# A change to a kernel

A Trainium2 kernel in raw Bass. Each change is traced through the code before it is run; then its result is given, and at the end why.

## The inputs

The reference program's inputs, by name, type and shape:

~~~text
x: float32 [3125, 128]
src: int32 [100000]
dst: int32 [100000]
L0_gnn_Wl0: float32 [128, 256]
L0_gnn_bl0: float32 [256]
L0_gnn_Wr0: float32 [128, 256]
L0_gnn_Wl1: float32 [256, 128]
L0_gnn_bl1: float32 [128]
L0_gnn_Wr1: float32 [256, 128]
L0_gnn_scale0: float32 []
L0_gnn_scale1: float32 []
L1_gnn_in_W: float32 [128, 128]
L1_gnn_in_b: float32 [128]
L1_gnn_dn_W: float32 [3, 128, 128]
L1_gnn_dn_b: float32 [3, 128]
L1_gnn_dn_g: float32 [3, 128]
L1_gnn_dn_beta: float32 [3, 128]
L1_gnn_pool_w: float32 [3, 128]
L1_gnn_bot_W: float32 [128, 128]
L1_gnn_bot_b: float32 [128]
L1_gnn_up_W: float32 [3, 256, 128]
L1_gnn_up_b: float32 [3, 128]
L1_gnn_up_g: float32 [3, 128]
L1_gnn_up_beta: float32 [3, 128]
L1_gnn_out_W: float32 [128, 128]
L1_gnn_out_b: float32 [128]
~~~

## The kernel

This version passes the check below. Parts that the changes do not touch are left out, as marked.

~~~python
from contextlib import ExitStack
import concourse.bass as bass
from concourse import mybir
ALU = mybir.AluOpType
ACT = mybir.ActivationFunctionType
AX = mybir.AxisListType
F32 = mybir.dt.float32
F16 = mybir.dt.float16
BF16 = mybir.dt.bfloat16
FP8 = mybir.dt.float8e4
I32 = mybir.dt.int32
U32 = mybir.dt.uint32
P = 128
NODES, FEAT, EDGES = 3125, 128, 100000
TILES = -(-NODES // P)
TAIL = NODES - (TILES - 1) * P
PAD = TILES * P
BLOCKS = 7
BLOCK = 448
COLS = BLOCKS * BLOCK
assert NODES <= COLS <= PAD
WIN = 8
WINDOWS = COLS // WIN
SLOTS = 384
CHUNKS = SLOTS // P
GRAIN = 32
ROWS = (EDGES - SLOTS) // GRAIN + 1
GROUPS = 4
KEYS = TILES * WIN
CHUNK_DESTS = ((0, 6), (0, WIN), (5, WIN))
LATE_WINDOWS = (NODES - 1) // WIN
BATCH = 8
BATCHES = WINDOWS // BATCH
PAIRS = WINDOWS // 2
BATCH_PAIRS = BATCH // 2
HOT_STEPS = 1 + CHUNKS
BUILD_BANKS = 6
COUNT = 0.125
MOST = 15 * COUNT
BLOCK_BATCHES = BLOCK // (BATCH * WIN)
FIRST_SUMS = 6
SUMS_PER_PAIR = 2
CHECKS = -(-BATCHES // 2)
CHECK_LAG = BATCH_PAIRS * BLOCK_BATCHES + 4
EP, EC = 125, 800
DMA = 16
GEN_STEPS = EC + TILES
SUMS = [("agg", 0), ("agg", 1), ("agg", 2), ("deg", 0), ("agg", 3), ("agg", 4), ("deg", 1), ("agg", 5), ("deg", 2),
        ("agg", 6), ("deg", 3)] + [("agg", u) for u in range(7, 12)]
LEVEL_NODES = (NODES, NODES // 2, NODES // 4, NODES // 8)
CONVS = (("in", 0, 0, 1, None), ("dn", 0, 1, 1, 0), ("dn", 1, 2, 1, 1), ("dn", 2, 3, 1, 2), ("bot", 3, 4, 1, None),
         ("up", 2, 5, 2, 0), ("up", 1, 7, 2, 1), ("up", 0, 9, 2, 2), ("out", 0, 11, 1, None))
W_SLOTS = 12
POOLED = (2, 3, 4)
UNSCALED = (1, 5)
FIRST_UNIT = 3
V_IN_B, V_DN_B, V_DN_G, V_DN_BETA, V_POOL, V_BOT_B, V_UP_B, V_UP_G, V_UP_BETA, V_OUT_B = 0, 1, 4, 7, 10, 13, 14, 17, 20, 23
V_ROWS = 24
HALF = 12 * P
UNIT_SCALE = 8192.0
RSQRT_MAGIC = 1597463007.0
GROUPS4 = [(t, min(4, TILES - t)) for t in range(0, TILES, 4)]
GROUPS2 = [(t, min(2, TILES - t)) for t in range(0, TILES, 2)]
TANH_CLAMP = 7.99881172180175781
BELOW_1 = 1.0 - 2.0 ** -24
TANH_P = (-2.76076847742355e-16, 2.00018790482477e-13, -8.60467152213735e-11, 5.12229709037114e-08,
          1.48572235717979e-05, 6.37261928875436e-04, 4.89352455891786e-03)
TANH_Q = (1.19825839466702e-06, 1.18534705686654e-04, 2.26843463243900e-03, 4.89352518554385e-03)
FAN = 16
WHOLE_STEPS = (4096, 256, 16, 1)
INDEX_STEPS = WHOLE_STEPS[1:]
def score_keys(level):
    return [(2 * level + half, WHOLE_STEPS) for half in range(2)]
def tie_keys(level):
    return [k for lv in range(level - 1, -1, -1) for k in score_keys(lv)] + [(6, INDEX_STEPS)]
def gnn_kernel(nc, a, out):
    with ExitStack() as ctx:
        def sb(name, shape, dt):
            return ctx.enter_context(nc.sbuf_tensor(name, shape, dt))
        def sem(name):
            return ctx.enter_context(nc.semaphore(name))
        def dram(name, shape, dt):
            return nc.dram_tensor(name, shape, dt, kind="Internal").ap()
        last_row = dram("last_row", (EDGES // GRAIN,), F32)
        src_table = dram("src_table", (ROWS, SLOTS), I32)
        dst_table = dram("dst_table", (ROWS, SLOTS), I32)
        dk_dram = dram("dk_dram", (4, 2 * TILES, P), F32)
        xs_dram = dram("xs_dram", (3, P, PAD), F32)
        gen_table = {n: dram(f"gen_table{n}", (PAD, n), F16) for n in (256, 512)}
        adj = sb("adj", [P, TILES * PAD], FP8)
        region1 = sb("region1", [P, 6400], F32)
        region2 = sb("region2", [P, 6400], F32)
        region3 = sb("region3", [P, 6400], F32)
        ident = sb("ident", [P, P], F32)
        iota_lo = sb("iota_lo", [P, P, 2], BF16)
        iota_key = sb("iota_key", [P, KEYS, 2], BF16)
        win_base = sb("win_base", [P, GROUPS], F32)
        row_f = sb("row_f", [P, GROUPS], F32)
        row_i = sb("row_i", [P, GROUPS], U32)
        uncovered = sb("uncovered", [P, 2 * GROUPS], F32)
        chunk2_dest = sb("chunk2_dest", [P, GROUPS], F32)
        parts = sb("parts", [P, 6400], F32)
        nodebuf = sb("nodebuf", [P, PAD], F32)
        weights = sb("weights", [P, W_SLOTS, P], F32)
        scales = sb("scales", [P, 2], F32)
        vec_rows = sb("vec_rows", [V_ROWS, P], F32)
        vecs = sb("vecs", [P, V_ROWS], F32)
# ... lines 108 to 111 left out
        bn = sb("bn", [P, 10], F32)
        block_sums = sb("block_sums", [P, BLOCKS], F32)
        tiny = sb("tiny", [P, 12, TILES], F32)
        dcol = sb("dcol", [P, 4, 2, TILES], F32)
# ... lines 116 to 139 left out
        def halves(level):
            return (0, HALF), (HALF, NODES if level == 0 else COLS)
        def tiles(ap):
            return ap.rearrange("p (t f) -> p t f", t=TILES)
        def per_node(col, n=FEAT):
            return col.rearrange("p (t o) -> p t o", o=1).broadcast_to((P, TILES, n))
# ... lines 146 to 164 left out
        d_all = region1[:, PAD:PAD + COLS]
        k_all = region3[:, 0:COLS]
        abs_w = parts[:, 3200:3200 + W_SLOTS * P].rearrange("p (s f) -> p s f", s=W_SLOTS)
        diag_fits = region1[:, 4800:4800 + 7 * P].rearrange("p (n f) -> p n f", n=7)
# ... lines 169 to 171 left out
        last_all = region1[:, 1024:1024 + EDGES // GRAIN]
        compared = region2[:, 0:EDGES // GRAIN]
        edge_src = region2[:, 3200:3200 + GROUPS * SLOTS].bitcast(I32).rearrange("p (g s) -> p g s", g=GROUPS)
        edge_dst = region2[:, 4800:4800 + GROUPS * SLOTS].bitcast(I32).rearrange("p (g s) -> p g s", g=GROUPS)
        work = [region1[:, 4352 + SLOTS * k:4352 + SLOTS * (k + 1)] for k in range(4)]
        lo_rows = region2[:, 0:GROUPS * SLOTS].rearrange("p (g s) -> p g s", g=GROUPS)
        key_rows = region2[:, 1600:1600 + GROUPS * SLOTS].rearrange("p (g s) -> p g s", g=GROUPS)
        by_edge = region1[:, 0:CHUNKS * 512].bitcast(BF16).rearrange("p (k b c w) -> p k b c w", k=2, c=CHUNKS, w=BATCH)
        hot_lo = region3[:, 0:2 * CHUNKS * BATCH * 64].bitcast(BF16).rearrange(
            "p (r c j n i) -> p r c j n i", r=2, c=CHUNKS, j=BATCH_PAIRS, i=2)
        hot_key = region1[:, 1600:1600 + 2 * CHUNKS * BATCH * KEYS // 2].bitcast(BF16).rearrange(
            "p (r c j n i) -> p r c j n i", r=2, c=CHUNKS, j=BATCH_PAIRS, i=2)
        loops = region3[:, 3100:3100 + P]
        excess_junk = parts[:, 3200:3200 + TILES * BATCH * WIN].bitcast(BF16).rearrange("p (t n) -> p t n", t=TILES)
        adj_words = adj[:, :].bitcast(U32).rearrange("p (t n) -> p t n", t=TILES)
        psum = ctx.enter_context(nc.psum_tensor("psum", [P, 8, 512], F32))
        edges_in = sem("edges_in")
        table_in = sem("table_in")
        last_picked = sem("last_picked")
        last_out = sem("last_out")
        last_back = sem("last_back")
        pool_step = sem("pool_step")
        consts_ready = sem("consts_ready")
        rows_known = sem("rows_known")
        gathered = [sem(f"gathered{g}") for g in range(GROUPS)]
        keyed = sem("keyed")
        turned = sem("turned")
        by_edge_ready = sem("by_edge_ready")
        dve_step = sem("dve_step")
        hot_ready = sem("hot_ready")
        pair_done = sem("pair_done")
        bank_free = sem("bank_free")
        loops_ready = sem("loops_ready")
        excess_ready = sem("excess_ready")
        sums0_done = sem("sums0_done")
        sums0_out = sem("sums0_out")
        adj_placed = sem("adj_placed")
        adj_ready = sem("adj_ready")
        pads_zeroed = sem("pads_zeroed")
        x_in = sem("x_in")
        weights_in = sem("weights_in")
        vec_turned = sem("vec_turned")
        abs_ready = sem("abs_ready")
        bound_ready = sem("bound_ready")
        diag_ready = sem("diag_ready")
        row_ready = sem("row_ready")
        centered = sem("centered")
        squared = sem("squared")
        h0_ready = sem("h0_ready")
        h0_squared = sem("h0_squared")
# ... lines 222 to 280 left out
        gen_table_out = sem("gen_table_out")
        gen_ids_in = sem("gen_ids_in")
        gen_rows_in = [sem(f"gen_rows_in{n}") for n in range(len(SUMS))]
        gen_ids_ready = sem("gen_ids_ready")
        gen_hot_ready = sem("gen_hot_ready")
        gen_used = sem("gen_used")
        gen_summed = sem("gen_summed")
        gen_degrees_back = sem("gen_degrees_back")
        block = ctx.enter_context(nc.Block())
        N_WEIGHTS = 15
        def chunk_keys(pair):
            return [(0 if pair >= LATE_WINDOWS // 2 else j0 * TILES, j1 * TILES) for j0, j1 in CHUNK_DESTS]
        loop_parts = [sum(-(-(c + 1) * BLOCK // P) - c * BLOCK // P for c in range(b + 1)) for b in range(BLOCKS)]
        def row_of(vector):
            return vector.rearrange("(o n) -> o n", o=1)
        def load_x(eng, signal):
            whole = (TILES - 1) * P
            eng.dma_start(nodebuf[:, 0:whole].rearrange("p (t f) -> p t f", f=FEAT),
                          a["x"][0:whole, :].rearrange("(t p) f -> p t f", p=P)).then_inc(signal, DMA)
            eng.dma_start(nodebuf[0:TAIL, whole:PAD], a["x"][whole:NODES, :]).then_inc(signal, DMA)
        @block.sync
        def _(sp):
            sp.dma_start(dst_in, a["dst"].rearrange("(p c) -> p c", p=EP)).then_inc(edges_in, DMA)
            sp.wait_ge(last_picked, 1)
            sp.dma_start(last_row.rearrange("(p c) -> p c", p=EP), last_in).then_inc(last_out, DMA)
# ... lines 306 to 315 left out
            for i, (kind, level, slot, slots, norm) in enumerate(CONVS):
# ... lines 317 to 325 left out
                if i == 0 or CONVS[i - 1][1] != level:
                    if i == 0:
                        sp.wait_ge(proj_done, 2 * TILES)
                    sp.wait_ge(blocks_out, BLOCKS * (FIRST_UNIT + i))
                    sp.dma_start(d_all, row[0:1, 0:COLS].broadcast_to((P, COLS))).then_inc(db_in, DMA)
                    if level > 0:
# ... lines 332 to 343 left out
        def _(pool):
            pool.memset(ident[:], 0.0).then_inc(pool_step, 1)
            pool.wait_ge(pool_step, 1)
            pool.affine_select(out=ident[:], in_=ident[:], compare_op=ALU.not_equal, fill=1.0, base=0,
                               pattern=[[-1, P]], channel_multiplier=1).then_inc(consts_ready, 1)
            pool.iota(win_base[:], pattern=[[P * WIN, GROUPS]], base=0, channel_multiplier=WIN,
                      allow_small_or_imprecise_dtypes=True).then_inc(consts_ready, 1)
            pool.iota(iota_lo[:], pattern=[[1, P], [0, 2]], base=0, channel_multiplier=0,
                      allow_small_or_imprecise_dtypes=True).then_inc(consts_ready, 1)
            pool.iota(iota_key[:], pattern=[[1, KEYS], [0, 2]], base=0, channel_multiplier=0,
                      allow_small_or_imprecise_dtypes=True).then_inc(consts_ready, 1)
            pool.memset(ones[:], 1.0).then_inc(consts_ready, 1)
            pool.memset(below_full[:], -MOST).then_inc(consts_ready, 1)
            for n, step in enumerate(WHOLE_STEPS):
                pool.iota(steps_iota[:, n, :], pattern=[[step, FAN]], base=-sum(WHOLE_STEPS[:n]), channel_multiplier=0,
                          allow_small_or_imprecise_dtypes=True).then_inc(consts_ready, 1)
            pool.iota(keys[:, 6, :], pattern=[[-P, TILES]], base=4095, channel_multiplier=-1,
                      allow_small_or_imprecise_dtypes=True).then_inc(consts_ready, 1)
            pool.memset(adj_words[:, :, COLS // 4:PAD // 4], 0).then_inc(adj_placed, 1)
            pool.wait_ge(rows_known, 1)
            pool.wait_ge(table_in, 4 * DMA)
            for g in range(GROUPS):
                for rows, table in ((edge_src, src_table), (edge_dst, dst_table)):
                    pool.indirect_dma_start(out=rows[:, g, :], out_offset=None, in_=table,
                                            in_offset=bass.IndirectOffsetOnAxis(ap=row_i[:, g:g + 1], axis=0)
                                            ).then_inc(gathered[g], DMA)
            pool.wait_ge(loops_ready, 1)
            for b in range(BLOCKS):
                pool.wait_ge(bank_free, BUILD_BANKS + BATCH_PAIRS * BLOCK_BATCHES * (b + 1))
                for t in range(b * BLOCK // P, -(-(b + 1) * BLOCK // P)):
                    c0, c1 = max(t * P, b * BLOCK), min((t + 1) * P, (b + 1) * BLOCK)
                    diag = adj[:, t * PAD + c0:t * PAD + c1]
                    pool.tensor_tensor(diag, diag, loops[:, c0 - t * P:c1 - t * P], ALU.add, saturate=False).then_inc(adj_ready, 1)
            pool.wait_ge(flag_ready, 1)
            general = pool.value_load(flag[0:1, 0:1], min_val=0, max_val=1)
            with pool.If(general > 0):
                pool.wait_ge(sums0_out, BLOCKS)
                pool.iota(gen_cols, pattern=[[1, COLS]], base=0, channel_multiplier=0,
                          allow_small_or_imprecise_dtypes=True).then_inc(gen_const, 1)
                pool.iota(gen_nodes, pattern=[[P, TILES]], base=0, channel_multiplier=1,
                          allow_small_or_imprecise_dtypes=True).then_inc(gen_const, 1)
                pool.memset(gen_kept[:, :, P:2 * P], 0.0).then_inc(gen_const, 1)
                pool.wait_ge(gen_const, 3)
                for ids, edges in ((gen_all_src, a["src"]), (gen_all_dst, a["dst"])):
                    pool.dma_start(ids[0:EP, :], edges.rearrange("(p c) -> p c", p=EP)).then_inc(gen_ids_in, DMA)
                pool.wait_ge(gen_ids_in, 2 * DMA)
                tables = 0
                for n, (what, which) in enumerate(SUMS):
# ... lines 392 to 413 left out
                    def self_loops(t):
                        pool.tensor_scalar(gen_hot, gen_cols, gen_nodes[:, t:t + 1], COUNT, ALU.is_equal, ALU.mult).then_inc(gen_hot_ready, 1)
                    self_loops(0)
                    with pool.Fori(0, EC) as c:
# ... lines 418 to 432 left out
        def _(dve):
            steps = [0]
            def step(ins):
                ins.then_inc(dve_step, 1)
                steps[0] += 1
                dve.wait_ge(dve_step, steps[0])
            def rsqrt(to, of, half):
                v = nc.vector
                step(v.tensor_scalar(half.bitcast(I32), of.bitcast(I32), 1, None, ALU.logical_shift_right))
                step(v.tensor_scalar(to.bitcast(I32), half.bitcast(I32), -1.0, RSQRT_MAGIC, ALU.mult, ALU.add))
                for _ in range(3):
                    step(v.tensor_tensor(half, to, to, ALU.mult))
                    step(v.scalar_tensor_tensor(half, half, -0.5, of, ALU.mult, ALU.mult))
                    step(v.scalar_tensor_tensor(to, half, 1.5, to, ALU.add, ALU.mult))
            def inverse_norms(inv, norm, squares_sum):
                half = tiny[:, 11, :]
                step(nc.vector.tensor_scalar(norm, squares_sum, 1e-30, None, ALU.max))
                rsqrt(inv, norm, half)
                step(nc.vector.tensor_scalar(inv, inv, 1e12, None, ALU.min))
                step(nc.vector.tensor_tensor(norm, squares_sum, inv, ALU.mult))
            def layernorm(src, to, junk, n):
                total, inv = tiny[:, 0, :], tiny[:, 1, :]
                step(nc.vector.tensor_reduce(total, tiles(src), AX.X, ALU.add))
                step(nc.vector.tensor_scalar(total, total, -1.0 / FEAT, None, ALU.mult))
                nc.vector.tensor_tensor(tiles(src), tiles(src), per_node(total), ALU.add).then_inc(centered, 1)
                dve.wait_ge(centered, n)
                dve.wait_ge(squared, n)
                step(nc.vector.tensor_reduce(total, tiles(junk), AX.X, ALU.add))
                step(nc.vector.tensor_scalar(total, total, 1.0 / FEAT, 1e-5, ALU.mult, ALU.add))
                rsqrt(inv, total, tiny[:, 11, :])
                return nc.vector.scalar_tensor_tensor(tiles(to), tiles(src), 0.0, per_node(inv), ALU.max, ALU.mult)
            def fit_powers(c0, c1, psum_cols):
                bits = bn[:, 0:1] if c1 - c0 == 1 else tiny[:, 10, 0:c1 - c0]
                f, u = fit[:, c0:c1], unfit[:, c0:c1]
                step(nc.vector.tensor_scalar(bits, psum_cols, 2.0 ** -100, None, ALU.max))
                step(nc.vector.tensor_scalar(bits.bitcast(I32), bits.bitcast(I32), 0x7F800000, None, ALU.bitwise_and))
                step(nc.vector.tensor_scalar(f.bitcast(I32), bits.bitcast(I32), -1.0, float(268 << 23), ALU.mult, ALU.add))
                step(nc.vector.tensor_scalar(u.bitcast(I32), f.bitcast(I32), -1.0, float(254 + 3 << 23), ALU.mult, ALU.add))
            fixed = [i for i in range(len(CONVS)) if i not in UNSCALED]
            fitted = [0]
            def fit_weights(i):
                _, _, slot, slots, _ = CONVS[i]
                fitted[0] += 1
                nc.vector.tensor_scalar(diag_fit, ident[:], fit[:, i:i + 1], None, ALU.mult).then_inc(diag_ready, 1)
                dve.wait_ge(row_ready, fitted[0] - len(fixed) + 1)
                w = weights[:, slot:slot + slots, :]
                row = psum[:, 7:8, 0:P].broadcast_to((P, slots, P))
                nc.vector.tensor_tensor(w, w, row, ALU.mult).then_inc(weights_fit, 1)
                dve.wait_ge(weights_fit, fitted[0])
# ... lines 482 to 486 left out
            for g in range(GROUPS):
                step(nc.vector.tensor_scalar(compared, last_all, win_base[:, g:g + 1], 0.0, ALU.is_lt, ALU.add,
                                             accum_out=row_f[:, g:g + 1]))
            nc.vector.tensor_scalar(row_i[:], row_f[:], float(ROWS - 1), None, ALU.min).then_inc(rows_known, 1)
            dve.wait_ge(x_in, 2 * DMA)
            layernorm(nodebuf[:], nodebuf[:], region3[:, 0:PAD], 1).then_inc(h0_ready, 1)
            dve.wait_ge(h0_squared, 1)
            step(nc.vector.tensor_reduce(tiny[:, 2, :], tiles(region3[:, 0:PAD]), AX.X, ALU.add))
            norm0 = tiny[:, 3, :]
            inverse_norms(tiny[:, 4, :], norm0, tiny[:, 2, :])
            step(nc.vector.tensor_scalar(tiny[:, 4, :], tiny[:, 4, :], UNIT_SCALE, None, ALU.mult))
            nc.vector.tensor_tensor(tiles(region3[:, PAD:2 * PAD]), tiles(nodebuf[:]), per_node(tiny[:, 4, :]), ALU.mult).then_inc(scaled0, 1)
            dve.wait_ge(hi0_ready, 1)
            nc.vector.tensor_tensor(parts0[:, :, 1, :], tiles(region3[:, PAD:2 * PAD]), parts0[:, :, 0, :], ALU.subtract).then_inc(parts0_ready, 1)
            dve.wait_ge(parts0_ready, 1)
            step(nc.vector.tensor_scalar(chunk2_dest[:], win_base[:], float(LATE_WINDOWS * WIN), float(CHUNK_DESTS[2][0]),
                                         ALU.is_lt, ALU.mult))
            for g in range(GROUPS):
# ... lines 505 to 510 left out
                step(nc.vector.tensor_scalar(loc, edge_dst[:, g, :], win_base[:, g:g + 1], None, ALU.subtract))
                nc.vector.tensor_copy(lo_rows[:, g, :], low)
                nc.vector.tensor_scalar(late[:, 0:P], loc[:, 0:P], float(CHUNK_DESTS[0][1]), None, ALU.is_ge)
                step(nc.vector.tensor_scalar(late[:, P:SLOTS], loc[:, P:SLOTS], float(WIN), None, ALU.is_ge))
                for n, (s0, s1, first_dest) in enumerate(((0, 2 * P, 0.0), (2 * P, SLOTS, chunk2_dest[:, g:g + 1]))):
                    step(nc.vector.scalar_tensor_tensor(outside[:, s0:s1], loc[:, s0:s1], first_dest, late[:, s0:s1],
                                                        ALU.is_lt, ALU.max, accum_out=uncovered[:, 2 * g + n:2 * g + n + 1]))
                step(nc.vector.scalar_tensor_tensor(loc, loc, float(TILES), high, ALU.mult, ALU.add))
                nc.vector.scalar_tensor_tensor(loc, outside, 4096.0, loc, ALU.mult, ALU.max).then_inc(keyed, 1)
            dve.wait_ge(vec_turned, 1)
            step(nc.vector.tensor_copy(vecs[:], psum[:, 7, 0:V_ROWS]))
            dve.wait_ge(by_edge_ready, 2 * GROUPS)
            nc.vector.tensor_scalar(loops, ident[:], COUNT, None, ALU.mult).then_inc(loops_ready, 1)
            for b in range(BATCHES):
                r, late = b % 2, b == BATCHES - 1
                if b >= 2:
                    dve.wait_ge(pair_done, (b - 1) * BATCH_PAIRS)
                lo_of = by_edge[:, 0, b].rearrange("p c (j i) -> p (c j) i", i=2)
                nc.vector.tensor_tensor(hot_lo[:, r].rearrange("p c j n i -> p (c j) n i"),
                                        iota_lo[:].rearrange("p (o n) i -> p o n i", o=1).broadcast_to((P, CHUNKS * BATCH_PAIRS, P, 2)),
                                        lo_of.rearrange("p q (o i) -> p q o i", o=1).broadcast_to((P, CHUNKS * BATCH_PAIRS, P, 2)),
                                        ALU.is_equal).then_inc(hot_ready, 1)
                for c in range(CHUNKS):
                    k0, k1 = chunk_keys(BATCH_PAIRS * b + (BATCH_PAIRS - 1 if late else 0))[c]
                    key_of = by_edge[:, 1, b, c].rearrange("p (j o i) -> p j o i", o=1, i=2)
                    nc.vector.tensor_tensor(hot_key[:, r, c, :, k0:k1, :],
                                            iota_key[:, k0:k1, :].rearrange("p (o n) i -> p o n i", o=1).broadcast_to((P, BATCH_PAIRS, k1 - k0, 2)),
                                            key_of.broadcast_to((P, BATCH_PAIRS, k1 - k0, 2)),
                                            ALU.is_equal).then_inc(hot_ready, 1)
            def general_degrees(level):
                dve.wait_ge(gen_summed, level + 1)
                if level > 0:
                    dve.wait_ge(deg_ready, level)
                nc.vector.memset(gen_degrees[:, COLS:PAD], 1.0).then_inc(gen_degrees_back, 1)
                for b in range(BLOCKS):
                    nc.vector.tensor_copy(gen_degrees[:, b * BLOCK:(b + 1) * BLOCK], psum[:, b, 0:BLOCK]).then_inc(gen_degrees_back, 1)
                dve.wait_ge(gen_degrees_back, (BLOCKS + 1) * (level + 1))
            def degrees(level, by_edges):
                if by_edges:
# ... lines 550 to 561 left out
            def blocks_of(unit, b0, b1, take):
                for b in range(b0, b1):
                    if b in (0, 4):
                        dve.wait_ge(agg_half, 2 * unit + (1 if b == 0 else 2))
                    take(b).then_inc(blocks_out, 1)
            def first_agg(to):
                return lambda b: nc.vector.tensor_scalar(to[:, b * BLOCK:(b + 1) * BLOCK], psum[:, b, 0:BLOCK],
                                                         1.0 / (UNIT_SCALE * COUNT), None, ALU.mult)
            def project(layer, width, bias, factor, to):
                for t in range(TILES):
                    m = layer * TILES + t
                    dve.wait_ge(proj_ready, m + 1)
                    tmp = proj_tmp[:, t % 2, 0:width]
                    step(nc.vector.tensor_tensor(tmp, psum[:, t % 4, 256:256 + width], bias[:], ALU.add))
                    nc.vector.scalar_tensor_tensor(to[:, t, :], psum[:, t % 4, 0:width], factor[:, t:t + 1], tmp,
                                                   ALU.mult, ALU.add).then_inc(proj_done, 1)
                    if layer == 0 and t > 0:
                        positive_squares(t - 1)
                if layer == 0:
                    positive_squares(TILES - 1)
            def positive_squares(t):
                dve.wait_ge(proj_done, t + 1)
                nc.vector.scalar_tensor_tensor(junk1[:, t, :], out0[:, t, :], 0.0, out0[:, t, :], ALU.max, ALU.mult,
                                               accum_out=tiny[:, 9, t:t + 1]).then_inc(h1_squared, 1)
            def agg_factor(layer, norm):
                dve.wait_ge(norm_ready, layer + 1)
                factor, other, total = tiny[:, 5, :], tiny[:, 6, :], tiny[:, 7, :]
                step(nc.vector.tensor_copy(total, psum[:, 7, 0:TILES]))
                inverse_norms(factor, other, total)
                step(nc.vector.tensor_scalar(factor, factor, scales[:, layer:layer + 1], None, ALU.mult))
                step(nc.vector.tensor_tensor(factor, factor, norm, ALU.mult))
                return factor
# ... lines 594 to 598 left out
            step(nc.vector.tensor_scalar(search[:, 19:20], psum[:, 0, 481:482], 0.0, None, ALU.is_gt))
            nc.vector.tensor_tensor(flag[:], search[:, 18:19], search[:, 19:20], ALU.max).then_inc(flag_ready, 1)
            dve.wait_ge(flag_ready, 1)
            general = dve.value_load(flag[0:1, 0:1], min_val=0, max_val=1)
            def layers(by_edges):
# ... lines 604 to 628 left out
                for n, i in enumerate(fixed):
                    nc.vector.tensor_scalar(diag_fits[:, n, :], ident[:], fit[:, i:i + 1], None, ALU.mult).then_inc(diag_ready, 1)
                if by_edges:
                    blocks_of(0, 4, BLOCKS, first_agg(agg0t))
                else:
                    dve.wait_ge(sums0_out, BLOCKS)
                    dve.sem_inc(blocks_out, BLOCKS)
                dve.wait_ge(row_ready, 1)
# ... lines 637 to 743 left out
                    def total(ins):
                        ins.then_inc(totals_in, 1)
                        totals[0] += 1
                        dve.wait_ge(totals_out, totals[0])
# ... lines 748 to 754 left out
                        def tie_link(ins):
                            ins.then_inc(tie_step[level], 1)
                            tie_counts[0] += 1
                            dve.wait_ge(tie_step[level], tie_counts[0])
                        def tie_total(ins):
                            ins.then_inc(tie_in[level], 1)
                            tie_counts[1] += 1
                            dve.wait_ge(tie_out[level], tie_counts[1])
# ... lines 763 to 768 left out
                for i, (kind, level, slot, slots, norm) in enumerate(CONVS):
# ... lines 770 to 783 left out
                    for t in range(TILES if i not in POOLED else 0):
                        dve.wait_ge(hi_ready, TILES * i + min(t - t % 4 + 4, TILES))
                        v.scalar_tensor_tensor(parts0[:, t, 1, :], psum[:, 4 + t // 4 % 4, (t % 4) * P:(t % 4 + 1) * P],
                                               dcol[:, level, 0, t:t + 1], parts0[:, t, 0, :], ALU.mult, ALU.subtract
# ... lines 788 to 796 left out
                    blocks_of(unit, 0, BLOCKS, lambda b: v.scalar_tensor_tensor(
                        agg_t[:, b * BLOCK:(b + 1) * BLOCK], psum[:, b, 0:BLOCK], unfit[:, i:i + 1], d_all[:, b * BLOCK:(b + 1) * BLOCK],
                        ALU.mult, ALU.mult, accum_out=block_sums[:, b:b + 1]))
                    dve.wait_ge(blocks_out, BLOCKS * (unit + 1))
                    real = agg_t[:, 0:NODES] if level == 0 else agg_t[:, 0:COLS]
                    kept = k_all
# ... lines 803 to 812 left out
                    else:
# ... lines 814 to 818 left out
                        for c0, c1 in halves(level):
                            if level == 0:
                                v.tensor_scalar(agg_t[:, c0:c1], agg_t[:, c0:c1], minus_mean, None, ALU.add).then_inc(v_centered, 1)
                            else:
                                v.scalar_tensor_tensor(agg_t[:, c0:c1], agg_t[:, c0:c1], minus_mean, kept[:, c0:c1],
# ... lines 824 to 853 left out
        def _(act):
# ... lines 855 to 867 left out
            act.wait_ge(centered, 1)
            nc.scalar.activation(region3[:, 0:PAD], nodebuf[:], ACT.Square).then_inc(squared, 1)
            act.wait_ge(h0_ready, 1)
            nc.scalar.activation(region3[:, 0:PAD], nodebuf[:], ACT.Square).then_inc(h0_squared, 1)
            act.wait_ge(scaled0, 1)
            nc.scalar.activation(parts0[:, :, 0, :], tiles(region3[:, PAD:2 * PAD]), ACT.Copy).then_inc(hi0_ready, 1)
            act.wait_ge(parts0_ready, 1)
            act.dma_start(wl0[:], a["L0_gnn_Wl0"]).then_inc(w2_ready, DMA)
# ... lines 876 to 882 left out
            for g in range(GROUPS):
                for k in range(2):
                    act.wait_ge(turned, 2 * g + k + 1)
                    n = P // BATCH
                    nc.scalar.activation(by_edge[:, k, g * n:(g + 1) * n],
                                         psum[:, 2 * (g % 2) + k, 0:CHUNKS * P].rearrange("p (c b w) -> p b c w", c=CHUNKS, w=BATCH),
                                         ACT.Copy).then_inc(by_edge_ready, 1)
            for g, (t0, n) in enumerate(GROUPS4):
                act.wait_ge(h0_turned, g + 1)
                nc.scalar.activation(h0t[:, t0 * P:(t0 + n) * P], psum[:, g % 4, 0:n * P], ACT.Copy).then_inc(h0t_ready, 1)
            act.sem_inc(bank_free, BUILD_BANKS)
            adj_dests = adj[:, :].rearrange("p (t n) -> p t n", t=TILES)
            def count_excess(n):
                c0, c1 = 2 * n * BATCH * WIN, min(2 * (n + 1) * BATCH * WIN, COLS)
                act.wait_ge(adj_ready, loop_parts[(c1 - 1) // BLOCK])
                if n > 0:
                    act.wait_ge(excess_ready, n)
                nc.scalar.activation(excess_junk[:, :, 0:c1 - c0], adj_dests[:, :, c0:c1], ACT.Relu,
                                     bias=below_full[:], accum_out=excess[:, n:n + 1]).then_inc(excess_ready, 1)
            def first_sums(b):
                act.wait_ge(sums0_done, b + 1)
                nc.scalar.activation(agg0t[:, b * BLOCK:(b + 1) * BLOCK], psum[:, 6 + b % 2, 0:BLOCK], ACT.Copy,
                                     scale=1.0 / (UNIT_SCALE * COUNT)).then_inc(sums0_out, 1)
            for q in range(PAIRS):
                act.wait_ge(pair_done, q + 1)
                nc.scalar.activation(adj_dests[:, :, 2 * WIN * q:2 * WIN * (q + 1)],
                                     psum[:, q % BUILD_BANKS, 0:2 * KEYS].rearrange("p (j t) -> p t j", t=TILES),
                                     ACT.Copy, scale=COUNT, saturate=False).then_inc(bank_free, 1)
                b, at = divmod(q - 2 * BATCH_PAIRS * BLOCK_BATCHES - FIRST_SUMS, BATCH_PAIRS * BLOCK_BATCHES)
                if b >= 0 and at == 0:
                    first_sums(b)
                n, at = divmod(q + 1 - 2 * BATCH_PAIRS - CHECK_LAG, 2 * BATCH_PAIRS)
                if n >= 0 and at == 0:
                    count_excess(n)
# ... lines 917 to 920 left out
            first_sums(BLOCKS - 1)
            act.wait_ge(blocks_out, BLOCKS)
            act.wait_ge(agg_zeroed, 1)
            nc.scalar.activation(squares, agg0t, ACT.Square).then_inc(sq_ready, 1)
# ... lines 925 to 929 left out
            for t in range(TILES):
                act.wait_ge(h1_ready, t // 2 + 1)
                nc.scalar.activation(parts1[:, t, 0, :], out0[:, t, :], ACT.Copy, scale=tiny[:, 4, t:t + 1]).then_inc(hi1_ready, 1)
                if t % 2 or t == TILES - 1:
# ... lines 934 to 936 left out
                    nc.scalar.activation(h1t[:, :, t0 * P:(t0 + n) * P],
                                         psum[:, g % 4, 0:2 * n * P].rearrange("p (m n) -> p m n", m=2), ACT.Copy).then_inc(h1t_ready, 1)
            act.wait_ge(blocks_out, 3 * BLOCKS)
            act.wait_ge(agg_zeroed, 3)
            nc.scalar.activation(squares1, agg1t, ACT.Square).then_inc(sq_ready, 1)
# ... lines 942 to 952 left out
            for i, (kind, level, slot, slots, norm) in enumerate(CONVS):
# ... lines 954 to 966 left out
                if norm is not None:
                    normed += 1
                    for h, (c0, c1) in enumerate(halves(level)):
                        act.wait_ge(v_centered, 2 * normed - 1 + h)
                        nc.scalar.activation(squares[:, c0:c1], agg_t[:, c0:c1], ACT.Square, accum_out=bn[:, 5 + h:6 + h]).then_inc(v_squared, 1)
                    act.wait_ge(coef_ready, normed)
                    if kind == "dn" and level > 0:
# ... lines 974 to 978 left out
        def input_bound(pe, i):
            _, _, slot, slots, _ = CONVS[i]
            for k in range(slots):
                last = pe.matmul(psum[:, 7, 16 + i:17 + i], abs_w[:, slot + k, :], bounds[:, slot + k:slot + k + 1],
                                 start=(k == 0), stop=(k == slots - 1))
            return last
        def fit_row(pe, n):
            pe.wait_ge(diag_ready, n + 1)
            pe.matmul(psum[:, 7, 0:P], ones[:], diag_fit, start=True, stop=True).then_inc(row_ready, 1)
        @block.tensor
        def _(pe):
            pe.wait_ge(consts_ready, 11)
            for g in range(GROUPS):
                pe.wait_ge(keyed, g + 1)
                for k, rows in enumerate((lo_rows, key_rows)):
                    if g >= 2:
                        pe.wait_ge(by_edge_ready, 2 * (g - 2) + k + 1)
                    for c in range(CHUNKS):
                        last = pe.transpose(psum[:, 2 * (g % 2) + k, c * P:(c + 1) * P], rows[:, g, c * P:(c + 1) * P], ident[:])
                    last.then_inc(turned, 1)
            for g, (t0, n) in enumerate(GROUPS4):
                pe.wait_ge(by_edge_ready, 2 * GROUPS)
                if g >= 4:
                    pe.wait_ge(h0t_ready, g - 3)
                for t in range(t0, t0 + n):
                    last = pe.transpose(psum[:, g % 4, (t - t0) * P:(t - t0 + 1) * P], nodebuf[:, t * P:(t + 1) * P], ident[:])
                last.then_inc(h0_turned, 1)
            pe.wait_ge(h0t_ready, len(GROUPS4))
            pe.wait_ge(weights_in, N_WEIGHTS * DMA)
            pe.transpose(psum[:, 7, 0:V_ROWS], vec_rows[:], ident[0:V_ROWS, 0:V_ROWS]).then_inc(vec_turned, 1)
            pe.wait_ge(parts0_ready, 1)
            block_pairs = BATCH_PAIRS * BLOCK_BATCHES
            def first_sums(b, n0, n1):
                if n0 == 0:
                    pe.wait_ge(adj_placed, 1)
                    pe.wait_ge(adj_ready, loop_parts[b])
                    if b >= 2:
                        pe.wait_ge(sums0_out, b - 1)
                for n in range(n0, n1):
                    t, k = n // 2, n % 2
                    last = pe.matmul(psum[:, 6 + b % 2, 0:BLOCK], parts0[:, t, k, :],
                                     adj[:, t * PAD + b * BLOCK:t * PAD + (b + 1) * BLOCK], start=(n == 0), stop=(n == 2 * TILES - 1))
                if n1 == 2 * TILES:
                    last.then_inc(sums0_done, 1)
            pe.wait_ge(vec_turned, 1)
            sums = 0
            for q in range(PAIRS):
                b, j = q // BATCH_PAIRS, q % BATCH_PAIRS
                r = b % 2
                if j == 0:
                    pe.wait_ge(hot_ready, HOT_STEPS * (b + 1))
                pe.wait_ge(bank_free, q + 1)
                for i in range(2):
                    for n, c in enumerate((1, 0, 2)):
                        k0, k1 = chunk_keys(q)[c]
                        last = pe.matmul(psum[:, q % BUILD_BANKS, i * KEYS + k0:i * KEYS + k1], hot_lo[:, r, c, j, :, i],
                                         hot_key[:, r, c, j, k0:k1, i], start=(n == 0), stop=(n == CHUNKS - 1))
                last.then_inc(pair_done, 1)
                b, at = divmod(q - block_pairs - FIRST_SUMS, block_pairs)
                if b >= 0 and at < TILES:
                    first_sums(b, SUMS_PER_PAIR * at, SUMS_PER_PAIR * (at + 1))
                    sums = b * 2 * TILES + SUMS_PER_PAIR * (at + 1)
            first_sums(BLOCKS - 2, sums - (BLOCKS - 2) * 2 * TILES, 2 * TILES)
            def general_sum(n, weight, rows):
                first = n * GEN_STEPS
                def products(lhs, k_rows, begin, end):
                    for k in range(len(lhs)):
                        for b in range(BLOCKS):
                            last = pe.matmul(psum[:, b, 0:BLOCK], lhs[k], gen_hot[0:k_rows, b * BLOCK:(b + 1) * BLOCK],
                                             start=begin and k == 0, stop=end and k == len(lhs) - 1)
                    last.then_inc(gen_used, 1)
                    return last
                pe.wait_ge(gen_hot_ready, first + 1)
                products(weight(0), P, True, False)
                with pe.Fori(0, EC) as c:
                    pe.wait_ge(gen_hot_ready, c + (first + 2))
# ... lines 1055 to 1059 left out
            def edge_aggregate(unit, weight, ready, first, products=None):
                for g in range(3, len(GROUPS4) if products else 0):
                    products(g)
                if unit > 0:
                    pe.wait_ge(blocks_out, BLOCKS * unit)
                if ready is not None:
                    pe.wait_ge(ready, first + TILES - 1)
# ... lines 1067 to 1072 left out
            def bound_all():
                pe.wait_ge(abs_ready, 1)
                pe.matmul(psum[:, 7, 32:35], ones[:], search[:, 0:3], start=True, stop=True)
                for i in range(len(CONVS)):
                    bound = input_bound(pe, i)
                bound.then_inc(bound_ready, 1)
            def fast_aggregate(unit, weight, ready, first, products=None):
                for half, (b0, b1) in enumerate(((0, 4), (4, BLOCKS))):
                    if unit > 0:
                        pe.wait_ge(blocks_out, BLOCKS * (unit - 1) + (4 if half == 0 else BLOCKS))
                    for t in range(TILES):
                        if half == 0 and ready is not None:
# ... lines 1085 to 1093 left out
            def row_norms(pairs):
                for t in range(TILES):
                    for m, sq in enumerate(pairs):
                        last = pe.matmul(psum[:, 7, t:t + 1], sq[:, t * P:(t + 1) * P], ones[:, 0:1],
                                         start=(m == 0), stop=(m == len(pairs) - 1))
                last.then_inc(norm_ready, 1)
            def project(layer, sums, rows, wl, wr, width):
                for t in range(TILES):
                    m = layer * TILES + t
                    if t >= 4:
                        pe.wait_ge(proj_done, m - 3)
                    for col, lhs, w in ((0, sums, wl), (256, rows, wr)):
                        for k in range(len(lhs)):
                            last = pe.matmul(psum[:, t % 4, col:col + width], lhs[k][:, t * P:(t + 1) * P], w[k],
                                             start=(k == 0), stop=(k == len(lhs) - 1))
                    last.then_inc(proj_ready, 1)
            def degree_sums(level, by_edges):
                pe.wait_ge(kept_ready, level + 1)
                if by_edges:
# ... lines 1113 to 1120 left out
                    pe.sem_inc(gen_summed, 1)
                    pe.wait_ge(gen_degrees_back, (BLOCKS + 1) * (level + 1))
                    for t in range(TILES):
                        last = pe.matmul(psum[:, 7, t:t + 1], gen_degrees[0:1, t * P:(t + 1) * P], ones[0:1, 0:1], start=True, stop=True)
                    last.then_inc(deg_ready, 1)
                else:
                    for d in range(TILES):
                        for t in range(TILES):
                            last = pe.matmul(psum[:, 7, d:d + 1], adj[:, t * PAD + d * P:t * PAD + (d + 1) * P], kept16[:, t:t + 1],
                                             start=(t == 0), stop=(t == TILES - 1))
                    last.then_inc(deg_ready, 1)
            def turn_degrees(level):
                pe.wait_ge(dk_ready, level + 1)
                pe.transpose(psum[0:2 * TILES, 7, P:2 * P], dcol[:, level].rearrange("p v t -> p (v t)"), ident[:]).then_inc(dk_turned, 1)
            pe.wait_ge(bank_free, BUILD_BANKS + PAIRS)
            pe.wait_ge(flag_sums_in, 1)
            pe.matmul(psum[:, 0, 480:482], ones[:], search[:, 16:18], start=True, stop=True).then_inc(flag_sums_out, 1)
            first_sums(BLOCKS - 1, 0, 2 * TILES)
            pe.wait_ge(flag_ready, 1)
            general = pe.value_load(flag[0:1, 0:1], min_val=0, max_val=1)
            def layers(by_edges):
                aggregate = edge_aggregate if by_edges else fast_aggregate
                pe.wait_ge(sums0_out, BLOCKS)
                bound_all()
                if by_edges:
                    aggregate(0, lambda t, k: parts0[:, t, k, :], None, 0)
                else:
                    pe.sem_inc(agg_half, 2)
                fixed = len(CONVS) - len(UNSCALED)
                pe.wait_ge(blocks_out, 4)
                pe.wait_ge(diag_ready, fixed)
                for n in range(fixed):
                    last = pe.matmul(psum[:, n // 4, n % 4 * P:(n % 4 + 1) * P], ones[:], diag_fits[:, n, :], start=True, stop=True)
                last.then_inc(row_ready, 1)
                pe.wait_ge(sq_ready, 1)
                row_norms([squares])
                pe.wait_ge(blocks_out, BLOCKS)
                pe.wait_ge(w2_ready, 8 * DMA)
                pe.wait_ge(weights_fit, fixed)
# ... lines 1160 to 1187 left out
                for i, (kind, level, slot, slots, norm) in enumerate(CONVS):
# ... lines 1189 to 1192 left out
                    else:
                        pe.wait_ge(xt_half, sum(c[4] is not None for c in CONVS[:i]))
                    rest = i > 0 and CONVS[i - 1][4] is not None
                    if i in POOLED:
# ... lines 1197 to 1204 left out
                        for r, n in enumerate(rounds):
                            totals += 1
                            pe.wait_ge(totals_in, totals)
                            pe.matmul(psum[:, 7, 0:n], ones[:], search[:, 16:16 + n], start=True, stop=True).then_inc(totals_out, 1)
                            if 1 <= r <= len(GROUPS4):
                                g = r - 1
# ... lines 1211 to 1217 left out
                        with pe.If(tied > 0):
                            rounds = [n for _, steps in tie_keys(level - 1) for n in [FAN] * len(steps) + [2]]
                            for r, n in enumerate(rounds):
                                pe.wait_ge(tie_in[level - 1], r + 1)
                                pe.matmul(psum[:, 7, 0:n], ones[:], search[:, 16:16 + n], start=True, stop=True).then_inc(tie_out[level - 1], 1)
                        degree_sums(level, by_edges)
                        turn_degrees(level)
                    if i in UNSCALED:
# ... lines 1226 to 1228 left out
                        fit_row(pe, len(CONVS) - len(UNSCALED) + n)
                    pe.wait_ge(dkrows_ready, max(c[1] for c in CONVS[:i + 1]) + 1)
                    if kind == "up":
                        up += 1
                        pe.wait_ge(xs_in, DMA * up)
                    pe.wait_ge(weights_fit, len(CONVS) - len(UNSCALED) + sum(u <= i for u in UNSCALED))
                    inputs = [nodes_t, skip_t][:slots]
                    waited = [not rest]
                    def products(g):
                        t0, n = GROUPS4[g]
                        if g >= 4:
                            pe.wait_ge(lo_ready, TILES * i + 4 * (g - 3))
                        for t in range(t0, t0 + n):
                            if t * P == HALF and not waited[0]:
                                pe.wait_ge(xt_ready, i)
                                waited[0] = True
                            for k, x in enumerate(inputs):
                                last = pe.matmul(psum[:, 4 + g % 4, (t - t0) * P:(t - t0 + 1) * P], x[:, t * P:(t + 1) * P],
                                                 weights[:, slot + k, :], start=(k == 0), stop=(k == slots - 1))
                        last.then_inc(hw_ready, 1)
# ... lines 1249 to 1262 left out
_INS = ["x", "src", "dst", "L0_gnn_Wl0", "L0_gnn_bl0", "L0_gnn_Wr0", "L0_gnn_Wl1", "L0_gnn_bl1", "L0_gnn_Wr1",
# ... lines 1264 to 1266 left out
def kernel(**inputs):
# ... lines 1268 to 1272 left out
    for name in _INS:
        x = np.ascontiguousarray(inputs[name]).reshape(inputs[name].shape or (1,))
        arrays["in_" + name] = x
        args[name] = nc.dram_tensor("in_" + name, x.shape, mybir.dt.from_np(x.dtype), kind="ExternalInput").ap()
    out = nc.dram_tensor("out", (NODES, FEAT), F32, kind="ExternalOutput").ap()
# ... lines 1278 to 1280 left out
~~~

## The check

Each version is built for the chip and then run in the instruction-level simulator with its race detector on. The run must end, and the outputs must be finite and agree with the reference within bounds. A version can fail by a data race, a semaphore race, a deadlock, NaN or inf, wrong values, a read of memory that it has not written, or a refusal by the build. The simulator fills memory that was never written with NaN and refuses most reads of bytes that still belong to an earlier tile.

## Change 1, to the kernel above

~~~diff
--- before.py
+++ after.py
@@ -38,10 +38,10 @@
 COUNT = 0.125
 MOST = 15 * COUNT
 BLOCK_BATCHES = BLOCK // (BATCH * WIN)
-FIRST_SUMS = 6
+FIRST_SUMS = 4
 SUMS_PER_PAIR = 2
 CHECKS = -(-BATCHES // 2)
-CHECK_LAG = BATCH_PAIRS * BLOCK_BATCHES + 4
+CHECK_LAG = 4
 EP, EC = 125, 800
 DMA = 16
 GEN_STEPS = EC + TILES
@@ -92,6 +92,7 @@
         region2 = sb("region2", [P, 6400], F32)
         region3 = sb("region3", [P, 6400], F32)
         ident = sb("ident", [P, P], F32)
+        ident16 = sb("ident16", [P, P], BF16)
         iota_lo = sb("iota_lo", [P, P, 2], BF16)
         iota_key = sb("iota_key", [P, KEYS, 2], BF16)
         win_base = sb("win_base", [P, GROUPS], F32)
@@ -181,7 +182,6 @@
             "p (r c j n i) -> p r c j n i", r=2, c=CHUNKS, j=BATCH_PAIRS, i=2)
         hot_key = region1[:, 1600:1600 + 2 * CHUNKS * BATCH * KEYS // 2].bitcast(BF16).rearrange(
             "p (r c j n i) -> p r c j n i", r=2, c=CHUNKS, j=BATCH_PAIRS, i=2)
-        loops = region3[:, 3100:3100 + P]
         excess_junk = parts[:, 3200:3200 + TILES * BATCH * WIN].bitcast(BF16).rearrange("p (t n) -> p t n", t=TILES)
         adj_words = adj[:, :].bitcast(U32).rearrange("p (t n) -> p t n", t=TILES)
         psum = ctx.enter_context(nc.psum_tensor("psum", [P, 8, 512], F32))
@@ -201,12 +201,11 @@
         hot_ready = sem("hot_ready")
         pair_done = sem("pair_done")
         bank_free = sem("bank_free")
-        loops_ready = sem("loops_ready")
+        ident16_ready = sem("ident16_ready")
         excess_ready = sem("excess_ready")
         sums0_done = sem("sums0_done")
         sums0_out = sem("sums0_out")
         adj_placed = sem("adj_placed")
-        adj_ready = sem("adj_ready")
         pads_zeroed = sem("pads_zeroed")
         x_in = sem("x_in")
         weights_in = sem("weights_in")
@@ -290,7 +289,6 @@
         N_WEIGHTS = 15
         def chunk_keys(pair):
             return [(0 if pair >= LATE_WINDOWS // 2 else j0 * TILES, j1 * TILES) for j0, j1 in CHUNK_DESTS]
-        loop_parts = [sum(-(-(c + 1) * BLOCK // P) - c * BLOCK // P for c in range(b + 1)) for b in range(BLOCKS)]
         def row_of(vector):
             return vector.rearrange("(o n) -> o n", o=1)
         def load_x(eng, signal):
@@ -367,13 +365,6 @@
                     pool.indirect_dma_start(out=rows[:, g, :], out_offset=None, in_=table,
                                             in_offset=bass.IndirectOffsetOnAxis(ap=row_i[:, g:g + 1], axis=0)
                                             ).then_inc(gathered[g], DMA)
-            pool.wait_ge(loops_ready, 1)
-            for b in range(BLOCKS):
-                pool.wait_ge(bank_free, BUILD_BANKS + BATCH_PAIRS * BLOCK_BATCHES * (b + 1))
-                for t in range(b * BLOCK // P, -(-(b + 1) * BLOCK // P)):
-                    c0, c1 = max(t * P, b * BLOCK), min((t + 1) * P, (b + 1) * BLOCK)
-                    diag = adj[:, t * PAD + c0:t * PAD + c1]
-                    pool.tensor_tensor(diag, diag, loops[:, c0 - t * P:c1 - t * P], ALU.add, saturate=False).then_inc(adj_ready, 1)
             pool.wait_ge(flag_ready, 1)
             general = pool.value_load(flag[0:1, 0:1], min_val=0, max_val=1)
             with pool.If(general > 0):
@@ -520,7 +511,7 @@
             dve.wait_ge(vec_turned, 1)
             step(nc.vector.tensor_copy(vecs[:], psum[:, 7, 0:V_ROWS]))
             dve.wait_ge(by_edge_ready, 2 * GROUPS)
-            nc.vector.tensor_scalar(loops, ident[:], COUNT, None, ALU.mult).then_inc(loops_ready, 1)
+            nc.vector.tensor_copy(ident16[:], ident[:]).then_inc(ident16_ready, 1)
             for b in range(BATCHES):
                 r, late = b % 2, b == BATCHES - 1
                 if b >= 2:
@@ -894,7 +885,7 @@
             adj_dests = adj[:, :].rearrange("p (t n) -> p t n", t=TILES)
             def count_excess(n):
                 c0, c1 = 2 * n * BATCH * WIN, min(2 * (n + 1) * BATCH * WIN, COLS)
-                act.wait_ge(adj_ready, loop_parts[(c1 - 1) // BLOCK])
+                act.wait_ge(bank_free, BUILD_BANKS + c1 // (2 * WIN))
                 if n > 0:
                     act.wait_ge(excess_ready, n)
                 nc.scalar.activation(excess_junk[:, :, 0:c1 - c0], adj_dests[:, :, c0:c1], ACT.Relu,
@@ -1010,8 +1001,7 @@
             block_pairs = BATCH_PAIRS * BLOCK_BATCHES
             def first_sums(b, n0, n1):
                 if n0 == 0:
-                    pe.wait_ge(adj_placed, 1)
-                    pe.wait_ge(adj_ready, loop_parts[b])
+                    pe.wait_ge(bank_free, BUILD_BANKS + block_pairs * (b + 1))
                     if b >= 2:
                         pe.wait_ge(sums0_out, b - 1)
                 for n in range(n0, n1):
@@ -1021,6 +1011,7 @@
                 if n1 == 2 * TILES:
                     last.then_inc(sums0_done, 1)
             pe.wait_ge(vec_turned, 1)
+            pe.wait_ge(ident16_ready, 1)
             sums = 0
             for q in range(PAIRS):
                 b, j = q // BATCH_PAIRS, q % BATCH_PAIRS
@@ -1031,8 +1022,11 @@
                 for i in range(2):
                     for n, c in enumerate((1, 0, 2)):
                         k0, k1 = chunk_keys(q)[c]
-                        last = pe.matmul(psum[:, q % BUILD_BANKS, i * KEYS + k0:i * KEYS + k1], hot_lo[:, r, c, j, :, i],
-                                         hot_key[:, r, c, j, k0:k1, i], start=(n == 0), stop=(n == CHUNKS - 1))
+                        pe.matmul(psum[:, q % BUILD_BANKS, i * KEYS + k0:i * KEYS + k1], hot_lo[:, r, c, j, :, i],
+                                         hot_key[:, r, c, j, k0:k1, i], start=(n == 0), stop=False)
+                    t, at = divmod(WIN * (2 * q + i), P)
+                    loops = psum[:, q % BUILD_BANKS, i * KEYS:(i + 1) * KEYS].rearrange("p (j t) -> p j t", t=TILES)[:, :, t]
+                    last = pe.matmul(loops, ident16[:], ident16[:, at:at + WIN], start=False, stop=True)
                 last.then_inc(pair_done, 1)
                 b, at = divmod(q - block_pairs - FIRST_SUMS, block_pairs)
                 if b >= 0 and at < TILES:
@@ -1132,10 +1126,10 @@
             def turn_degrees(level):
                 pe.wait_ge(dk_ready, level + 1)
                 pe.transpose(psum[0:2 * TILES, 7, P:2 * P], dcol[:, level].rearrange("p v t -> p (v t)"), ident[:]).then_inc(dk_turned, 1)
-            pe.wait_ge(bank_free, BUILD_BANKS + PAIRS)
+            first_sums(BLOCKS - 1, 0, TILES)
             pe.wait_ge(flag_sums_in, 1)
             pe.matmul(psum[:, 0, 480:482], ones[:], search[:, 16:18], start=True, stop=True).then_inc(flag_sums_out, 1)
-            first_sums(BLOCKS - 1, 0, 2 * TILES)
+            first_sums(BLOCKS - 1, TILES, 2 * TILES)
             pe.wait_ge(flag_ready, 1)
             general = pe.value_load(flag[0:1, 0:1], min_val=0, max_val=1)
             def layers(by_edges):
~~~

### Trace

1. The diff, hunk by hunk.
 - FIRST_SUMS goes 6→4 and CHECK_LAG 32→4.
 - `ident16` [128,128] BF16 is added, 256 bytes per partition.
 - The `loops` view of region3 goes.
 - Semaphore `loops_ready` becomes `ident16_ready`, `adj_ready` goes, and `adj_placed` stays declared.
 - `loop_parts` goes.
 - Pool: the diagonal adds on adj go, with their waits on `loops_ready` and `bank_free` and their `adj_ready` increments.
 - DVE: writes `ident16` instead of `loops`.
 - ACT: `count_excess` waits on `bank_free`.
 - PE `first_sums`: waits on `bank_free`; the waits on `adj_placed` and `adj_ready` go.
 - PE: waits on `ident16_ready`. Each window gets a fourth matmul into banks 0..5.
 - PE tail: the wait for `bank_free` 202 goes, and the last block's sums (bank 6) are split around the flag matmul (bank 0).

2. Sizes: TILES=25, PAD=3200, COLS=3136, PAIRS=196, BATCH_PAIRS=4, block_pairs=28, BATCHES=49, CHECKS=25, KEYS=200.

3. Is `ident16` written before use, and are its operands legal? DVE copies ident, and PE waits `ident16_ready` 1 before pair 0. DVE reaches the copy after `vec_turned` and `by_edge_ready` 8, both fed by PE work placed before that wait, so no cycle forms. Both operands are BF16 in SBUF and the output is fp32 in PSUM. The growth is 256 bytes; the full SBUF total cannot be formed, since allocations are left out.

4. Does the new matmul add the right element? Identity stationary times `ident16[:, at:at+8]` gives 1 where partition = at+j. The key is dest·25 + source tile.
 - q=0, i=0: t=0, at=0, columns j·25+0.
 - q=100, i=1: 8·201=1608, t=12, at=72.
 - q=195, i=1: 8·391=3128, t=24, at=56, so partitions 56..63.
 At most at=120, which ends at 128. Each lands on its destination's own node. The old adds also covered columns up to 3136, so the set of loops is unchanged. A count of 1 times COUNT on the copy out gives 0.125.

5. Do the accumulation bits hold? Chunk 1 goes first with start and covers all 200 columns of its window, so the strided `start=False` write finds its bits set. Window i=1 starts in the same bank only after window 0's four matmuls have been issued. PE writes land in issue order, and clearing bits leaves data alone, as the Trainium skill's PSUM page states. `stop` has no effect on the bits on hardware. The group is sound.

6. Is each adj block complete when `first_sums(b)` reads it? It waits `bank_free` ≥ 6+28(b+1). Only ACT raises that semaphore: 6 at the start, then one per pair copied. b=0 needs 34, pairs 0..27, columns 0..447. b=3 needs 118, pairs 0..111. b=6 needs 202, all 196. The blocks match exactly.

7. Can the new schedule stall? PE starts block b at q=32+28b and ends it at q=56+28b for b≤4. ACT reads block b at q=60+28b, after `sums0_done` b+1. At q=60 ACT waits for 1, issued after PE pair 56, and PE pairs 57..60 need from ACT only earlier bank copies; pair 60 also needs `hot_ready` 64 from DVE, whose batch 15 waits for `pair_done` 56. PE b=2 at q=88 needs `sums0_out` 1, issued by ACT at q=60. Block 5 runs at=0..23 over q=172..195, `sums`=298, and the tail takes n=48,49. ACT's in-loop calls are still b=0..4. No cycle appears.

8. `count_excess`: n=0 fires at q=11 and waits 6+8=14, while ACT has issued 18. n=23 fires at q=195 and waits 6+192=198. n=24 would wait 202. The calls after the loop are in left-out lines. `below_full` reached ACT through PE's `consts_ready` 11 and `pair_done`, so losing `adj_ready` costs nothing there.

9. The split tail: `first_sums(6,0,25)` has n0=0, so it waits `bank_free` 202 and `sums0_out` 5. That also covers the flag matmul's use of bank 0. The flag matmul clears bits in bank 0 only, so bank 6's open group continues at n=25, and `sums0_done` rises at n1=50. The removed explicit wait is replaced by an equal one.

10. The removed `adj_placed` wait: what did it protect? Pool writes `pool.memset(adj_words[:, :, COLS // 4:PAD // 4], 0).then_inc(adj_placed, 1)`, columns 3136..3199 of each tile. `first_sums` reads only up to 3135, so it does not need them itself.

11. Who reads the pads? `degree_sums` on the fast path reads `adj[:, t * PAD + d * P:t * PAD + (d + 1) * P]`. For d=0 that is 0..127 and for d=12 it is 1536..1663. For d=24 it is 3072..3199, which includes all 64 pad columns. Its printed wait is `kept_ready`.

12. Does another edge lead from the memset to PE? `consts_ready` 11 is made of affine_select, three iotas, two memsets, four step iotas and the keys iota, all before this memset. The old `adj_ready` came from Pool instructions after the memset and would have been a second edge; it is gone too. What follows the memset on Pool is waits and indirect DMAs incrementing `gathered`. Those increments come from DMA engines and report that the gathers landed. The Trainium skill's GPSIMD page says a Pool instruction's completion gates what waits on its own semaphore, and that successive Pool instructions are no barrier between the cores. The kernel itself puts `pool_step` between two Pool instructions on ident. After the gathers Pool only waits on `flag_ready` and loads the flag; in the fast case no printed Pool compute instruction signals PE.

13. Could a left-out line hold a wait on `adj_placed`? Parts of `fast_aggregate` and of the layers are not shown, so this stays open. The printed lines contain the increment and no waiter. In time the memset finishes long before, so zeros would be read; the problem would be ordering rather than values.

14. Weighing: the matmul self-loops, the block waits, the schedule and the split tail all close. What remains is the Pool memset of pad columns against PE's d=24 read, unordered by printed lines once both `adj_placed` and `adj_ready` are gone. Forecast: the race detector reports a data race on adj. The doubt is whether the Pool-issued gathers count as following the memset, or whether an unseen wait exists; either would make it pass.

Verdict before the run: it fails with a data race (chance of passing: 45 in 100).

### Result

The version failed with a data race.

~~~text
RaceCondition: Single-core race (core 0)
READ(adj) without proper synchronization with prior op WRITE(adj) which is Pool instruction #18, but this READ is only synchronized with Pool instructions through #17.
Prior Instruction I-138 :  PL Memset out=[dt.uint32@adj_set+784:[[20000, 128], [800, 25], [1, 16]]] mode=Const constant=0  update:S[adj_placed]++1
Current Instruction I-19347 :  PE Matmult out=[dt.float32@psum_set+3608:[[4096, 128], [1, 1]]] in=[dt.bfloat16@kept16_set:[[25, 128], [1, 1]], dt.float8e4@adj_set+3072:[[80000, 128], [1, 128]]] start_tensor_calc=True stop_tensor_calc=False tile_size=(128, 128) tile_position=(0, 0) 
~~~

## Trying a fix

Steps 10 to 12 found it. Pool's memset, uint32 +784 with 16 words, is bytes 3136..3199; PE's read at adj +3072 takes 128 bytes, and psum +3608 is bank 7, column 24, hence d=24. PE needs an `adj_placed` wait; beside `ident16_ready` it covers every later PE read.

~~~diff
--- before.py
+++ after.py
@@ -1013,4 +1013,5 @@
             pe.wait_ge(vec_turned, 1)
             pe.wait_ge(ident16_ready, 1)
+            pe.wait_ge(adj_placed, 1)
             sums = 0
             for q in range(PAIRS):
~~~

The memset itself raises `adj_placed`, so a PE wait for 1 orders it before every d=24 read. Pool issues it before its waits on `rows_known` and `table_in`, so no cycle forms. The count stays at 1 and no space is added. What remains is a second fault in left-out lines that relied on the removed `adj_ready` edges; the reported read comes late in the kernel, so this seems unlikely. Chance of passing: 90 in 100.

The patched version passed the check.

The run confirms the cause, and the patch cures the fault; the patched version was not run on a chip. `pe.wait_ge(adj_placed, 1)` brings back one wait that the change removed and places it earlier, before the pair loop. The pair matmuls do not read `adj`, so they now wait for a memset they do not need. The new self-loops, block waits and split tail stay.

## Why change 1 failed

The rule is the message's: a reader must be synchronized with Pool instructions through the one that wrote the bytes; an order through an earlier one is not enough. Before the change, `pe.wait_ge(adj_placed, 1)` in `first_sums` supplied that order.

On a chip nothing was run: the Trainium skill's GPSIMD page says completion gates what waits on the instruction's semaphore and does not hold back the next Pool instruction. The memset is issued before the gathers and the whole adjacency build, so stale pads are unlikely.

The trace in hindsight. The forecast of a data race was right. Steps 11 and 12 decided it, and both hold. Two doubts are settled. Step 13 left open a hidden waiter on `adj_placed`, which rested on left-out lines; the run shows that none protects this read. Step 14 asked whether the `gathered` increments might count as following the memset; they give PE no edge past #17. The patched version keeps the matmul self-loops, the `bank_free` waits, the new lags and the split tail of steps 3 to 9, and it meets the check.

To carry over. When a change removes a semaphore wait, list every write that the wait ordered, directly or by transitivity, such as padding cleared by an earlier instruction of the same engine, and check that each later reader of those bytes is still ordered after the write, not only the reader beside the deleted wait.
